# Two stacked residual self-attention layers, the first group-normalised, over 32 images

A Trainium2 kernel in raw Bass, and a series of changes to it. Each change is traced through the code, then its result is given.

The kernel unrolls every engine's stream over numbered slots; `Steps` tables give each image's loads, group norm and projections a slot relative to `start0(n)` and its stores one relative to `start1(n)`, and `LANES` gives attention tiles a slot in one of two lanes. PE scores a tile one slot ahead and attends it three slots later; ACT takes exponentials, DVE row maxima, inverses and tails, Pool lane 0's heads and tails, and SP issues loads, stores and the transposing `swing` DMAs. Operands are split into fp16 heads and tails in SBUF buffers that alternate by image, while PSUM holds `scores`, `mixed`, `bank_t` and `bank_w`. Counting semaphores order everything between engines, and each engine otherwise follows its own program order.

## The inputs

The reference program's inputs, by name, type and shape:

~~~text
x: float32 [32, 128, 32, 32]
L0_conv_gn_w: float32 [128]
L0_conv_gn_b: float32 [128]
L0_conv_qkv_w: float32 [384, 128]
L0_conv_qkv_b: float32 [384]
L0_conv_proj_w: float32 [128, 128]
L0_conv_proj_b: float32 [128]
L1_conv_Wq: float32 [16, 128]
L1_conv_bq: float32 [16]
L1_conv_Wk: float32 [16, 128]
L1_conv_bk: float32 [16]
L1_conv_Wv: float32 [128, 128]
L1_conv_bv: float32 [128]
L1_conv_gamma: float32 [1]
~~~

## The kernel

This version passes the check below. Parts that the changes do not touch are left out, as marked.

~~~python
from contextlib import ExitStack
import math
import concourse.bass as bass
from concourse import mybir
F32 = mybir.dt.float32
F16 = mybir.dt.float16
ALU = mybir.AluOpType
ACT = mybir.ActivationFunctionType
AX = mybir.AxisListType
IMAGES = 32
C = 128
N = 1024
HALF = 512
TILES = N // C
PER_HALF = TILES // 2
CQK = C // 8
GROUP = C // 32
EPS = 1e-5
W_UP = 64.0
P_UP = 4096.0
BN = 6
RING = 4
VW = C + 2
GN_STEPS = 7
ROOT_STEPS = 4
K_SIDE, Q_SIDE = 1, 0
PARTS = (K_SIDE, K_SIDE, Q_SIDE, Q_SIDE)
TURNED = (slice(0, C), slice(C, 2 * C))
X_BUFS = 3
PAIRED = 2
SWING, ATTEND, ADD = (1, 0), 3, 4
FIRST_SLOT = -16
SETUP_QK, SETUP_V, SETUP_FOLD, SETUP_QK1, SET_UP = -8, -5, -2, 1, 3
BIASED = -6
def start0(n):
    return n * TILES // 2 if n < PAIRED else (n - PAIRED // 2) * TILES
def start1(n):
    early = start0(PAIRED) + 1 + n * TILES
    return early if n < IMAGES - PAIRED else start1(IMAGES - PAIRED - 1) + TILES + (n - IMAGES + PAIRED) * TILES // 2
LAST_SLOT = start1(IMAGES - 1) + TILES // 2 + ADD
class Tile:
    def __init__(self, layer, n, t, lane, slot):
        self.layer, self.n, self.t, self.lane, self.slot = layer, n, t, lane, slot
        self.p = n % 2
def tiles_of_lane(lane):
    tiles = []
    for layer, start, paired in ((0, start0, range(PAIRED)), (1, start1, range(IMAGES - PAIRED, IMAGES))):
        for n in range(IMAGES):
            for t in range(TILES):
# ... lines 50 to 57 left out
LANES = [tiles_of_lane(lane) for lane in range(2)]
TILE_AT = [{tile.slot: tile for tile in tiles} for tiles in LANES]
class Steps:
    def __init__(self, *parts, first={}):
        steps = [(offset(n) if callable(offset) else start0(n) + offset, n, part)
                 for n in range(IMAGES) for part, offset in enumerate(first.get(n, parts))]
        steps.sort(key=lambda step: step[0])
        self.number = {step[1:]: i + 1 for i, step in enumerate(steps)}
        self.slots = {}
        for slot, n, part in steps:
            self.slots.setdefault(slot, []).append((Image(n), part))
    def at(self, slot):
        return self.slots.get(slot, [])
    def count(self, n, part):
        return self.number[n, part]
class Image:
    def __init__(self, n):
        self.n, self.p = n, n % 2
    def at_least(self, n):
        return self.n >= n
LOADS = Steps(-16)
LOADS_LEFT = -11
STATS = Steps(-12, -11, first={1: (-11, -11), 2: (-9, -8)})
GN = Steps(-10, -9, first={2: (-8, -7)})
ROOT, H_FULL = Steps(-8, first={1: (-9,), 2: (-6,)}), Steps(-7, first={1: (-8,), 2: (-5,)})
H_HEAD, H_TAIL = Steps(-7, first={2: (-5,)}), Steps(-6, first={1: (-7,), 2: (-4,)})
X_BIAS = Steps(-5, first={0: (0,), 1: (1,), 2: (0,), 3: (-4,)})
QK = Steps(-5, -4, -3, 0, first={0: (-5, -4, -3, -2), 1: (-4, -3, -2, -1), 2: (-4, -3, -2, 0)})
QK_SPLIT = Steps(-4, -3, -2, 1, first={0: (-5, -4, -3, -2), 1: (-3, -2, -1, 0), 2: (-3, -2, -1, 1)})
H_TAIL_FIRST = -6
V_SLOTS = {0: (-1, 0), 1: (-1, 0)}
QK1_SLOTS = {0: (6, 7), 1: (8, 11), IMAGES - 1: (10, 11)}
V1_SLOTS = {0: (8, 11), 1: (9, 10), IMAGES - 1: (13, 14)}
V, QK1, V1 = (0, 1), (2, 3), (4, 5)
W = Steps(1, 2, 11, 15, 12, 14,
          first={n: V_SLOTS.get(n, (1, 2)) + QK1_SLOTS.get(n, (11, 15)) + V1_SLOTS.get(n, (12, 14))
                 for n in (0, 1, IMAGES - 1)})
QK1_COPY = Steps(12, 16, first={n: tuple(slot + 1 for slot in QK1_SLOTS[n]) for n in QK1_SLOTS})
X1_BIAS = Steps(15, first={0: (9,), IMAGES - 1: (12,)})
STORE = Steps(lambda n: start1(n) + 9, lambda n: start1(n) + 13,
              first={n: (lambda n: start1(n) + 6, lambda n: start1(n) + 8)
                     for n in range(IMAGES - PAIRED, IMAGES)})
def every_slot(body, first, end=LAST_SLOT + 1):
    for slot in range(first, end):
        body(slot)
def build(nc, x, gn_w, gn_b, qkv_w, qkv_b, proj_w, proj_b, Wq, bq, Wk, bk, Wv, bv, gamma, out):
    ctx = ExitStack()
    with ctx:
        def sb(name, shape, dt=F32):
            return ctx.enter_context(nc.sbuf_tensor(name, shape, dt))
        def ps(name, shape):
            return ctx.enter_context(nc.psum_tensor(name, shape, F32))
        def sem(name):
            return ctx.enter_context(nc.semaphore(name))
# ... lines 112 to 145 left out
        h32 = sb("h32", [C, N])
        h_head = sb("h_head", [C, 2, N], F16)
        h_tail = sb("h_tail", [C, 2, N], F16)
        qk32 = sb("qk32", [C, 2, 2, HALF])
        qk_head = sb("qk_head", [C, 2, 2, N], F16)
        qk_tail = sb("qk_tail", [C, 2, 2, N], F16)
        v_head = sb("v_head", [C, 2, TILES, VW], F16)
        v_tail = sb("v_tail", [C, 2, TILES, C], F16)
        x1 = sb("x1", [C, 2, N])
        x1b = sb("x1b", [C, 2, N])
        qk1 = sb("qk1", [C, 2, 3, HALF], F16)
        qk1_masked = sb("qk1_masked", [C, HALF], F16)
        v1_head = sb("v1_head", [C, 2, TILES, VW], F16)
        v1_tail = sb("v1_tail", [C, 2, TILES, C], F16)
        y = sb("y", [C, 2, HALF])
        prob = sb("prob", [C, 2, N])
        rows = [sb(f"rows{l}", [C, 2, 2, N], F16) for l in range(2)]
        nmax = [sb(f"nmax{l}", [C, TILES]) for l in range(2)]
        ebias = sb("ebias", [C, TILES])
        rinv = [sb(f"rinv{l}", [C, TILES]) for l in range(2)]
        normal = [sb(f"normal{l}", [C, C]) for l in range(2)]
        pt = [sb(f"pt{l}", [C, RING, 2 * TILES, C], F16) for l in range(2)]
        scores = [ps(f"scores{l}", [C, N]) for l in range(2)]
        mixed = [ps(f"mixed{l}", [C, HALF]) for l in range(2)]
        bank_t, bank_w = (ps(f"bank_{b}", [C, HALF]) for b in "tw")
        w_qkv_loaded = sem("w_qkv_loaded")
        w_loaded = sem("w_loaded")
# ... lines 173 to 217 left out
        def swings(tile):
            return 16 * (tile.i // RING + 1)
        def qk_bank(im, j):
            if im.n == 0 and j in (1, 2):
                return scores[1][:, (j - 1) * HALF:j * HALF]
            return bank_t[:, :] if im.n else bank_w[:, :]
        def two_before(tile):
            return LANES[tile.lane][tile.i - 2] if tile.i >= 2 else None
        @block.sync
        def _(sp):
            col = lambda v: v.rearrange("(p a) -> p a", a=1)
            def load_x(im):
                if im.at_least(X_BUFS):
                    sp.wait_ge(x_biased, im.n - X_BUFS + 1)
                    sp.wait_ge(h32_done, im.n - X_BUFS + 1)
                    sp.wait_ge(h_head_done, im.n - X_BUFS + 1)
                sp.dma_start(x_raw[:, im.n % X_BUFS, :], x_img[im.n]).then_inc(x_loaded[im.n % X_BUFS], 16)
            def store_y(im, h):
                sp.wait_ge(y_done, im.n * TILES + PER_HALF * (h + 1))
                sp.dma_start(out_img[im.n, :, h * HALF:(h + 1) * HALF], y[:, h, :]).then_inc(y_stored[h], 16)
            def swing(tile):
# ... lines 239 to 244 left out
                sp.dma_start_transpose(pt[l][:, i % RING, :, :],
                                       rows[l][:, i % 2, :, :].rearrange("p s n -> p (s n)")
                                       ).then_inc(swung[l][i % RING], 16)
            def body(slot):
                for im, _ in LOADS.at(slot):
                    load_x(im)
                if tile := TILE_AT[0].get(slot - SWING[0]):
                    swing(tile)
                for im, h in STORE.at(slot):
                    store_y(im, h)
                if tile := TILE_AT[1].get(slot - SWING[1]):
                    swing(tile)
# ... lines 257 to 268 left out
            for h in range(2):
                sp.wait_ge(y_stored[h], 16 * IMAGES)
        @block.gpsimd
        def _(pool):
# ... lines 273 to 283 left out
            nc.gpsimd.affine_select(out=gm, in_=gm, compare_op=ALU.is_ge, fill=0.0, base=GROUP - 1,
                                    pattern=[[GROUP, C // GROUP], [0, GROUP]],
                                    channel_multiplier=-1).then_inc(consts_made, 1)
            nc.gpsimd.memset(v_head[:, :, :, C:VW], 1.0).then_inc(consts_made, 1)
            nc.gpsimd.memset(v1_head[:, :, :, C:VW], 1.0).then_inc(consts_made, 1)
            def stand_apart():
                pool.sem_inc(waited, 1)
            def head_row0(tile):
                pool.wait_ge(exped[0], tile.i + 1)
                stand_apart()
                if early := two_before(tile):
                    pool.wait_ge(swung[0][early.i % RING], swings(early))
                    stand_apart()
                nc.gpsimd.tensor_scalar(rows[0][:, tile.i % 2, 0, :], prob[:, tile.i % 2, :], 1.0, 1.0, ALU.mult,
                                        ALU.mult).then_inc(row_headed[0], 1)
            def tail_row0(tile):
                pool.wait_ge(row_headed[0], tile.i + 1)
                nc.gpsimd.tensor_tensor(rows[0][:, tile.i % 2, 1, :], prob[:, tile.i % 2, :],
                                        rows[0][:, tile.i % 2, 0, :], ALU.subtract).then_inc(row_tailed[0], 1)
            def gn_root_out(im):
                s = im.n * ROOT_STEPS
# ... lines 305 to 317 left out
                pool.wait_ge(gn_root, s + 3)
                nc.gpsimd.tensor_tensor(gs[:, 5:6], gnb[:, 0:1], gs[:, 7:8], ALU.subtract).then_inc(gn_root, 1)
            def h_full(im):
                pool.wait_ge(gn_root, im.n * ROOT_STEPS + ROOT_STEPS)
                stand_apart()
                nc.gpsimd.tensor_scalar(h32[:, :], x_raw[:, im.n % X_BUFS, :], gs[:, 4:5], gs[:, 5:6], ALU.mult,
                                        ALU.add).then_inc(h32_done, 1)
            def h_tail_out(im):
                pool.wait_ge(h_head_done, im.n + 1)
                pool.wait_ge(h32_done, im.n + 1)
                nc.gpsimd.tensor_tensor(h_tail[:, im.p, :], h32[:, :], h_head[:, im.p, :],
                                        ALU.subtract).then_inc(h_tail_done, 1)
            def x_bias(im):
                if im.n == 0:
                    pool.wait_ge(setup_dve, DVE_BIAS)
                if im.at_least(2):
                    pool.wait_ge(x1_done, im.n * TILES - TILES)
                    stand_apart()
                nc.gpsimd.tensor_scalar(xb[:, im.p, :], x_raw[:, im.n % X_BUFS, :], bias0[:, 0:1], 1.0, ALU.add,
                                        ALU.mult).then_inc(x_biased, 1)
            def x1_bias(im):
                pool.wait_ge(x1_done, im.n * TILES + TILES)
                stand_apart()
                if im.at_least(2):
                    pool.wait_ge(y_done, im.n * TILES - TILES)
                    stand_apart()
                nc.gpsimd.tensor_scalar(x1b[:, im.p, :], x1[:, im.p, :], gam_bv[:, 0:1], 1.0,
                                        ALU.add, ALU.mult).then_inc(x1_biased, 1)
            def qk_split(im, j):
                s, h = PARTS[j], j % 2
                part = (slice(None), im.p, s, slice(h * HALF, (h + 1) * HALF))
                pool.wait_ge(qk_out, QK.count(im.n, j))
                stand_apart()
                if im.n == 1 and j == 0:
                    pool.wait_ge(qk_tailed, 4)
                    stand_apart()
                nc.gpsimd.tensor_scalar(qk_head[part], qk32[:, s, h, :], 1.0, 1.0, ALU.mult,
                                        ALU.mult).then_inc(qk_headed, 1)
                pool.wait_ge(qk_headed, QK_SPLIT.count(im.n, j))
                nc.gpsimd.tensor_tensor(qk_tail[part], qk32[:, s, h, :], qk_head[part],
                                        ALU.subtract).then_inc(qk_tailed, 1)
            def body(slot):
                for im, _ in ROOT.at(slot):
                    gn_root_out(im)
                for im, _ in H_FULL.at(slot):
                    h_full(im)
                for im, _ in H_TAIL.at(slot):
                    if im.n:
                        h_tail_out(im)
                for im, _ in X1_BIAS.at(slot):
                    x1_bias(im)
                for im, _ in X_BIAS.at(slot):
                    x_bias(im)
                for im, j in QK_SPLIT.at(slot):
                    if im.n:
                        qk_split(im, j)
                if tile := TILE_AT[0].get(slot):
                    head_row0(tile)
                    tail_row0(tile)
            every_slot(body, FIRST_SLOT)
        @block.scalar
        def _(act):
            col = lambda v: v.rearrange("(p a) -> p a", a=1)
            def exponent0(tile):
                act.wait_ge(ebiased, tile.i + 1)
                if tile.i >= 2:
                    act.wait_ge(row_tailed[0], tile.i - 1)
                nc.scalar.activation(prob[:, tile.i % 2, :], scores[0][:, :], ACT.Exp,
                                     bias=ebias[:, tile.i % TILES:tile.i % TILES + 1], scale=1.0).then_inc(exped[0], 1)
            def exponent1(tile):
                act.wait_ge(maxed[1], tile.i + 1)
                nc.scalar.activation(scores[1][:, :], scores[1][:, :], ACT.Exp,
                                     bias=nmax[1][:, tile.i % TILES:tile.i % TILES + 1],
                                     scale=1.0).then_inc(exped[1], 1)
            def head_row1(tile):
                if early := two_before(tile):
                    act.wait_ge(swung[1][early.i % RING], swings(early))
                act.wait_ge(exped[1], tile.i + 1)
                nc.scalar.activation(rows[1][:, tile.i % 2, 0, :], scores[1][:, :], ACT.Copy,
                                     scale=P_UP).then_inc(row_headed[1], 1)
            def norm(tile):
                l = tile.lane
                act.wait_ge(inverted[l], tile.i + 1)
                nc.scalar.activation(normal[l][:, :], mixed[l][:, 0:C], ACT.Copy,
                                     scale=rinv[l][:, tile.i % TILES:tile.i % TILES + 1]).then_inc(normed[l], 1)
            def qk_copy_out(im, j):
                s, h = PARTS[j], j % 2
                act.wait_ge(qk_made, QK.count(im.n, j))
                if im.at_least(1):
                    act.wait_ge(qk_tailed, QK_SPLIT.count(im.n - 1, j))
                bias, scale = (b_q, C ** -0.5 / W_UP) if s == Q_SIDE else (b_k, 1.0 / W_UP)
                nc.scalar.activation(qk32[:, s, h, :], qk_bank(im, j), ACT.Identity, bias=bias[:, 0:1],
                                     scale=scale).then_inc(qk_out, 1)
            def qk1_mask_out(im, h):
                act.wait_ge(w_made, W.count(im.n, QK1[h]))
                nc.scalar.activation(qk1_masked[:, :], bank_w[:, :], ACT.Identity, bias=b1_masked[:, h:h + 1],
                                     scale=masks[:, h:h + 1]).then_inc(qk1_headed, 1)
            def qk1_copy(im, h):
                act.wait_ge(w_tailed, W.count(im.n, QK1[h]))
                queries, copy = ((slice(64, 128), slice(0, 64)), (slice(0, 64), slice(64, 128)))[h]
                nc.scalar.activation(qk1[copy, im.p, 2, :], qk1[queries, im.p, h, :],
                                     ACT.Copy).then_inc(qk1_copied, 1)
            def h_head_out(im):
                act.wait_ge(gn_root, im.n * ROOT_STEPS + ROOT_STEPS)
                if im.at_least(2):
                    act.wait_ge(w_made, W.count(im.n - 2, V[1]))
                nc.scalar.activation(h_head[:, im.p, :], x_raw[:, im.n % X_BUFS, :], ACT.Identity, bias=gs[:, 5:6],
                                     scale=gs[:, 4:5]).then_inc(h_head_done, 1)
            def v_head_out(im, h):
                act.wait_ge(w_made, W.count(im.n, V[h]))
                nc.scalar.activation(v_head[:, im.p, PER_HALF * h:PER_HALF * (h + 1), 0:C],
                                     bank_w[:, :].rearrange("p (t c) -> p t c", c=C), ACT.Copy,
                                     scale=1.0 / W_UP).then_inc(v_headed, 1)
            def v1_head_out(im, h):
                act.wait_ge(w_made, W.count(im.n, V1[h]))
                nc.scalar.activation(v1_head[:, im.p, PER_HALF * h:PER_HALF * (h + 1), 0:C],
                                     bank_w[:, :].rearrange("p (t c) -> p t c", c=C),
                                     ACT.Copy).then_inc(v1_headed, 1)
            def body(slot):
                for im, h in QK1_COPY.at(slot):
                    qk1_copy(im, h)
                if tile := TILE_AT[1].get(slot):
                    exponent1(tile)
                    head_row1(tile)
                if tile := TILE_AT[0].get(slot):
                    exponent0(tile)
                for im, part in W.at(slot):
                    if part in V:
                        v_head_out(im, part - V[0])
                    elif part in QK1:
                        qk1_mask_out(im, part - QK1[0])
                    else:
                        v1_head_out(im, part - V1[0])
                for im, j in QK.at(slot):
                    qk_copy_out(im, j)
                for im, _ in H_HEAD.at(slot):
                    h_head_out(im)
                for lane in range(2):
                    if tile := TILE_AT[lane].get(slot - ATTEND):
                        norm(tile)
            act.dma_start(gnw[:, :], col(gn_w)).then_inc(gn_loaded, 16)
            act.dma_start(gnb[:, :], col(gn_b)).then_inc(gn_loaded, 16)
            for dst, src in ((b_q, col(qkv_b[0:C])), (b_k, col(qkv_b[C:2 * C])),
                             (b_v, col(qkv_b[2 * C:3 * C])), (b_proj, col(proj_b)), (b1_v, col(bv)),
                             (gam, col(gamma).partition_broadcast(C))):
                act.dma_start(dst[:, :], src).then_inc(b_loaded, 16)
            act.wait_ge(consts_made, 8)
            nc.scalar.activation(warm[:, :], minus_half[:, :], ACT.Exp)
            every_slot(body, FIRST_SLOT, BIASED)
            act.wait_ge(b_loaded, 16 * B_LOADS)
            act.wait_ge(setup_dve, DVE_B_Q)
            every_slot(body, BIASED, SET_UP)
            act.wait_ge(b1_loaded, 16 * B1_LOADS)
            act.wait_ge(setup_dve, DVE_ALL)
            every_slot(body, SET_UP)
        @block.vector
        def _(dve):
            def row_max(tile):
                l = tile.lane
                dve.wait_ge(scored[l], tile.i + 1)
                nc.vector.reduce_max(nmax[l][:, tile.i % TILES:tile.i % TILES + 1], scores[l][:, :], AX.X,
                                     negate=True).then_inc(maxed[l], 1)
            def exp_bias(tile):
                at = slice(tile.i % TILES, tile.i % TILES + 1)
                dve.wait_ge(maxed[0], tile.i + 1)
                nc.vector.tensor_scalar(ebias[:, at], nmax[0][:, at], math.log(P_UP), 1.0,
                                        ALU.add, ALU.mult).then_inc(ebiased, 1)
            def invert(tile):
                l = tile.lane
                dve.wait_ge(attended[l], tile.i + 1)
                nc.vector.reciprocal(rinv[l][:, tile.i % TILES:tile.i % TILES + 1],
                                     mixed[l][:, C:C + 1]).then_inc(inverted[l], 1)
            def tail_row1(tile):
                dve.wait_ge(row_headed[1], tile.i + 1)
                nc.vector.scalar_tensor_tensor(out=rows[1][:, tile.i % 2, 1, :], in0=scores[1][:, :], scalar=P_UP,
                                               in1=rows[1][:, tile.i % 2, 0, :], op0=ALU.mult,
                                               op1=ALU.subtract).then_inc(row_tailed[1], 1)
            def x1_out(tile):
                n, t, cols = tile.n, tile.t, slice(tile.t * C, (tile.t + 1) * C)
                if t == 0:
                    dve.wait_ge(x_biased, n + 1)
                    if n >= 2:
                        dve.wait_ge(x1_biased, n - 1)
                nc.vector.tensor_tensor(x1[:, tile.p, cols], bank_t[:, TURNED[tile.lane]], xb[:, tile.p, cols],
                                        ALU.add).then_inc(x1_done, 1)
# ... lines 503 to 520 left out
            def gn_second(im):
# ... lines 522 to 527 left out
                nc.vector.tensor_copy(gs[:, 0:1], mean).then_inc(gn_dve, 1)
                nc.vector.tensor_tensor(gs[:, 1:2], mv[:, 0:1], mean, ALU.subtract).then_inc(gn_dve, 1)
                dve.wait_ge(gn_dve, s + 5)
                nc.vector.tensor_scalar(gs[:, 2:3], gs[:, 1:2], gs[:, 1:2], mv[:, 1:2],
                                        ALU.mult, ALU.add).then_inc(gn_dve, 1)
            def gn_third(im):
                dve.wait_ge(gn_pe, im.n * 2 + 2)
                nc.vector.tensor_scalar(gs[:, 6:7], bank_t[:, 1:2], EPS, 1.0, ALU.add,
                                        ALU.mult).then_inc(gn_dve, 1)
            def qk1_tail_out(im, h):
                dve.wait_ge(qk1_headed, im.n * 2 + h + 1)
                nc.vector.scalar_tensor_tensor(out=qk1[:, im.p, h, :], in0=bank_w[:, :], scalar=b1_qk[:, h:h + 1],
                                               in1=qk1_masked[:, :], op0=ALU.add,
                                               op1=ALU.subtract).then_inc(w_tailed, 1)
            def v_tail_out(im, h):
                dve.wait_ge(v_headed, im.n * 2 + h + 1)
                ts = slice(PER_HALF * h, PER_HALF * (h + 1))
                nc.vector.scalar_tensor_tensor(out=v_tail[:, im.p, ts, :],
                                               in0=bank_w[:, :].rearrange("p (t c) -> p t c", c=C),
                                               scalar=1.0 / W_UP, in1=v_head[:, im.p, ts, 0:C], op0=ALU.mult,
                                               op1=ALU.subtract).then_inc(w_tailed, 1)
            def v1_tail_out(im, h):
                dve.wait_ge(v1_headed, im.n * 2 + h + 1)
                ts = slice(PER_HALF * h, PER_HALF * (h + 1))
                nc.vector.tensor_tensor(v1_tail[:, im.p, ts, :], bank_w[:, :].rearrange("p (t c) -> p t c", c=C),
                                        v1_head[:, im.p, ts, 0:C], ALU.subtract).then_inc(w_tailed, 1)
            def h_tail_first():
                dve.wait_ge(h_head_done, 1)
                dve.wait_ge(h32_done, 1)
                nc.vector.tensor_tensor(h_tail[:, 0, :], h32[:, :], h_head[:, 0, :],
                                        ALU.subtract).then_inc(h_tail_done, 1)
            def qk_split_first(j):
                s, h = PARTS[j], j % 2
                part = (slice(None), 0, s, slice(h * HALF, (h + 1) * HALF))
                dve.wait_ge(qk_out, j + 1)
                nc.vector.tensor_copy(qk_head[part], qk32[:, s, h, :]).then_inc(qk_headed, 1)
                dve.wait_ge(qk_headed, j + 1)
                nc.vector.tensor_tensor(qk_tail[part], qk32[:, s, h, :], qk_head[part],
                                        ALU.subtract).then_inc(qk_tailed, 1)
            def setup_qk():
                dve.wait_ge(setup_pe, 2)
                for i, j in enumerate((K_SIDE, Q_SIDE)):
                    turned_w = mixed[0][:, j * C:(j + 1) * C]
                    nc.vector.tensor_scalar(w_head[:, j, :], turned_w, W_UP, 1.0,
                                            ALU.mult, ALU.mult).then_inc(setup_dve, 1)
                    dve.wait_ge(setup_dve, 2 * i + 1)
                    nc.vector.scalar_tensor_tensor(out=w_tail[:, j, :], in0=turned_w, scalar=W_UP,
                                                   in1=w_head[:, j, :], op0=ALU.mult,
                                                   op1=ALU.subtract).then_inc(setup_dve, 1)
                dve.wait_ge(b_loaded, 16 * B_LOADS)
                nc.vector.tensor_scalar(b_q[:, :], b_q[:, :], C ** -0.5, 1.0, ALU.mult,
                                        ALU.mult).then_inc(setup_dve, 1)
            def setup_v():
                dve.wait_ge(setup_pe, 4)
                nc.vector.tensor_copy(w_vproj_t[:, :], mixed[1][:, 0:C]).then_inc(setup_dve, 1)
                nc.vector.tensor_scalar(w1_v_t[:, :], mixed[1][:, C:2 * C], gam[:, 0:1], 1.0, ALU.mult,
                                        ALU.mult).then_inc(setup_dve, 1)
            def setup_fold():
                dve.wait_ge(setup_pe, 7)
                nc.vector.tensor_scalar(w_head[:, 2, :], mixed[1][:, 2 * C:3 * C], W_UP, 1.0,
                                        ALU.mult, ALU.mult).then_inc(setup_dve, 1)
                dve.wait_ge(setup_dve, DVE_FOLD - 1)
                nc.vector.scalar_tensor_tensor(out=w_tail[:, 2, :], in0=mixed[1][:, 2 * C:3 * C],
                                               scalar=W_UP, in1=w_head[:, 2, :], op0=ALU.mult,
                                               op1=ALU.subtract).then_inc(setup_dve, 1)
                nc.vector.tensor_tensor(bias0[:, :], mixed[0][:, 3 * C:3 * C + 1], b_proj[:, :],
                                        ALU.add).then_inc(setup_dve, 1)
                nc.vector.tensor_tensor(gam_bv[:, :], gam[:, :], b1_v[:, :], ALU.mult).then_inc(setup_dve, 1)
            def setup_qk1():
                for h in range(2):
                    for r in range(8):
                        src = 2 * C + (CQK if (r < 4) == (h == 0) else 0)
                        done = nc.vector.tensor_copy(w1_qk_t[:, h, r * CQK:(r + 1) * CQK],
                                                     mixed[0][:, src:src + CQK])
                done.then_inc(setup_dve, 1)
                dve.wait_ge(consts_made, 8)
                low, high = ident[:, 0:64], ident[:, 64:128]
                odd = lambda v: v.rearrange("p (g e) -> p g e", e=32)[:, :, CQK:2 * CQK]
                for j, cells in enumerate((odd(low), high[:, 32:64], low[:, 32:64], odd(high))):
                    axes = AX.XY if j in (0, 3) else AX.X
                    nc.vector.tensor_reduce(mask_parts[:, j:j + 1], cells, axes, ALU.add).then_inc(setup_dve, 1)
                dve.wait_ge(setup_dve, DVE_QK1 + 4)
                for h in range(2):
                    nc.vector.tensor_tensor(masks[:, h:h + 1], mask_parts[:, 2 * h:2 * h + 1],
                                            mask_parts[:, 2 * h + 1:2 * h + 2], ALU.add).then_inc(setup_dve, 1)
                dve.wait_ge(setup_dve, DVE_QK1 + 6)
                dve.wait_ge(b1_loaded, 16 * B1_LOADS)
                for h in range(2):
                    nc.vector.tensor_tensor(b1_masked[:, h:h + 1], masks[:, h:h + 1], b1_qk[:, h:h + 1],
                                            ALU.mult).then_inc(setup_dve, 1)
            def body(slot):
                if tile := TILE_AT[1].get(slot):
                    row_max(tile)
                if tile := TILE_AT[0].get(slot):
                    row_max(tile)
                    exp_bias(tile)
                added = [lane[slot - ADD] for lane in TILE_AT if slot - ADD in lane]
                for tile in added:
                    dve.wait_ge(turned[tile.lane], tile.i + 1)
                for tile in added:
                    (x1_out, y_out)[tile.layer](tile)
                if tile := TILE_AT[1].get(slot):
                    tail_row1(tile)
                for lane in TILE_AT:
                    if tile := lane.get(slot - ATTEND):
                        invert(tile)
                for im, part in W.at(slot):
                    if part in V:
                        v_tail_out(im, part - V[0])
                    elif part in QK1:
                        qk1_tail_out(im, part - QK1[0])
                    else:
                        v1_tail_out(im, part - V1[0])
                for im, h in STATS.at(slot):
                    gn_first(im, h)
                if slot == H_TAIL_FIRST:
                    h_tail_first()
                for im, step in GN.at(slot):
                    (gn_second, gn_third)[step](im)
                for im, j in QK_SPLIT.at(slot):
                    if im.n == 0:
                        qk_split_first(j)
            every_slot(body, FIRST_SLOT, SETUP_QK)
            setup_qk()
            every_slot(body, SETUP_QK, SETUP_V)
            setup_v()
            every_slot(body, SETUP_V, SETUP_FOLD)
            setup_fold()
            every_slot(body, SETUP_FOLD, SETUP_QK1)
            setup_qk1()
            every_slot(body, SETUP_QK1)
        @block.tensor
        def _(pe):
            mm = nc.tensor.matmul
            def split_product(dst, a_head, a_tail, b_head, b_tail, start=True, stop=True):
                mm(dst, a_head, b_head, start=start, stop=False)
                mm(dst, a_head, b_tail, start=False, stop=False)
                return mm(dst, a_tail, b_head, start=False, stop=stop)
            def scores_free(tile):
                if tile.i:
                    pe.wait_ge((exped[0], row_tailed[1])[tile.lane], tile.i)
            def score0(tile, h):
                p, t, into = tile.p, tile.t, scores[tile.lane]
                if h == 0:
                    scores_free(tile)
                    if t % PER_HALF < 2:
                        pe.wait_ge(qk_tailed, max(QK_SPLIT.count(tile.n, j) for j in range(3 if t < PER_HALF else 4)))
                ns, cols = slice(t * C, (t + 1) * C), slice(h * HALF, (h + 1) * HALF)
                done = split_product(into[:, cols],
                                     qk_head[:, p, Q_SIDE, ns], qk_tail[:, p, Q_SIDE, ns],
                                     qk_head[:, p, K_SIDE, cols], qk_tail[:, p, K_SIDE, cols])
                if h == 1:
                    done.then_inc(scored[tile.lane], 1)
            def score1(tile):
                n, p, t, into = tile.n, tile.p, tile.t, scores[tile.lane]
                scores_free(tile)
                if t < 2:
                    pe.wait_ge(qk1_copied, n * 2 + 2)
                half, ns = t // PER_HALF, slice((t % PER_HALF) * C, (t % PER_HALF + 1) * C)
                for h, low in enumerate((slice(0, 64), slice(64, 128))):
                    queries = half if h != half else 2
                    done = mm(into[:, h * HALF:(h + 1) * HALF], qk1[low, p, queries, ns],
                              qk1[low, p, h, :], start=True, stop=True)
                done.then_inc(scored[tile.lane], 1)
            def attend(tile):
                l, i, p = tile.lane, tile.i, tile.p
                r = i % RING
                vh, vt = ((v_head, v_tail), (v1_head, v1_tail))[tile.layer]
                pe.wait_ge(swung[l][r], swings(tile))
                if tile.t < 2:
                    pe.wait_ge(w_tailed, W.count(tile.n, (V, V1)[tile.layer][1]))
                if i:
                    pe.wait_ge(normed[l], i)
                for m in range(TILES):
                    head, tail = pt[l][:, r, m, :], pt[l][:, r, TILES + m, :]
                    mm(mixed[l][:, 0:C + 1], head, vh[:, p, m, 0:C + 1], start=(m == 0), stop=False)
                    mm(mixed[l][:, 0:C], head, vt[:, p, m, :], start=False, stop=False)
                    done = mm(mixed[l][:, 0:C + 1], tail, vh[:, p, m, 0:C + 1], start=False,
                              stop=(m == TILES - 1))
                done.then_inc(attended[l], 1)
            def adds_done(slot):
                for lane in TILE_AT:
                    if tile := lane.get(slot - ADD):
                        pe.wait_ge((x1_done, y_done)[tile.layer], tile.n * TILES + tile.t + 1)
            def evicted_here(slot):
                for im, j in QK.at(slot):
                    pe.wait_ge(qk_out, QK.count(im.n, j))
                for im, step in GN.at(slot):
                    pe.wait_ge(gn_dve, im.n * GN_STEPS + 6 + step)
            def back(tile):
                l = tile.lane
                pe.wait_ge(normed[l], tile.i + 1)
                nc.tensor.transpose(bank_t[:, TURNED[l]], normal[l][:, :], ident[:, :]).then_inc(turned[l], 1)
            def bank_t_read():
                if made["qk"]:
                    pe.wait_ge(qk_out, made["qk"])
                if made["gn"]:
                    pe.wait_ge(gn_dve, made["gn"])
            made = {"qk": 0, "gn": 0, "w": 0}
            def bank_w_read():
                if made["w"]:
                    pe.wait_ge(w_tailed, made["w"])
                made["w"] += 1
            def qk_project(im, j):
# ... lines 732 to 743 left out
            def v_project(im, h):
# ... lines 745 to 750 left out
                for j in range(PER_HALF):
                    ns = slice((PER_HALF * h + j) * C, (PER_HALF * h + j + 1) * C)
                    done = split_product(bank_w[:, j * C:(j + 1) * C], h_head[:, im.p, ns],
                                         h_tail[:, im.p, ns], w_head[:, 2, :], w_tail[:, 2, :])
                done.then_inc(w_made, 1)
            def qk1_project(im, h):
                pe.wait_ge(x1_done, im.n * TILES + PER_HALF * (h + 1))
                bank_w_read()
                mm(bank_w[:, :], w1_qk_t[:, h, :], x1[:, im.p, h * HALF:(h + 1) * HALF],
                   start=True, stop=True).then_inc(w_made, 1)
            def v1_project(im, h):
                pe.wait_ge(x1_done, im.n * TILES + PER_HALF * (h + 1))
                bank_w_read()
                for j in range(PER_HALF):
                    ns = slice((PER_HALF * h + j) * C, (PER_HALF * h + j + 1) * C)
                    done = mm(bank_w[:, j * C:(j + 1) * C], x1[:, im.p, ns], w1_v_t[:, :],
                              start=True, stop=True)
                done.then_inc(w_made, 1)
            def gn_product(im, step):
                bank_t_read()
                if step == 0:
                    if im.n == 0:
                        pe.wait_ge(consts_made, 6)
                    pe.wait_ge(gn_dve, im.n * GN_STEPS + 3)
                    src = mv[:, 0:1]
                else:
                    pe.wait_ge(gn_dve, im.n * GN_STEPS + 6)
                    src = gs[:, 2:3]
                made["gn"] = im.n * GN_STEPS + 6 + step
                mm(bank_t[:, step:step + 1], group_mean[:, :], src, start=True,
                   stop=True).then_inc(gn_pe, 1)
            def setup_turns():
                pe.wait_ge(w_qkv_loaded, 16 * 3)
                pe.wait_ge(consts_made, 8)
                for j in range(2):
                    nc.tensor.transpose(mixed[0][:, j * C:(j + 1) * C], w_qkv[:, j, :],
                                        ident[:, :]).then_inc(setup_pe, 1)
                pe.wait_ge(w_loaded, 16 * W_LOADS)
                nc.tensor.transpose(mixed[1][:, 0:C], w_proj[:, :], ident[:, :]).then_inc(setup_pe, 1)
                nc.tensor.transpose(mixed[1][:, C:2 * C], w1_v[:, :], ident[:, :]).then_inc(setup_pe, 1)
                pe.wait_ge(setup_dve, DVE_QK)
                nc.tensor.transpose(mixed[0][:, 2 * C:2 * C + 2 * CQK], w1_qk[:, :],
                                    ident[0:2 * CQK, 0:2 * CQK]).then_inc(setup_pe, 1)
            def setup_fold():
                pe.wait_ge(setup_dve, DVE_V)
                pe.wait_ge(b_loaded, 16 * B_LOADS)
                mm(mixed[1][:, 2 * C:3 * C], w_qkv[:, 2, :], w_vproj_t[:, :], start=True,
                   stop=True).then_inc(setup_pe, 1)
                mm(mixed[0][:, 3 * C:3 * C + 1], w_vproj_t[:, :], b_v[:, :], start=True,
                   stop=True).then_inc(setup_pe, 1)
            def body(slot):
                here = [lane.get(slot - ATTEND) for lane in TILE_AT]
                for tile in here:
                    if tile:
                        attend(tile)
                for im, part in W.at(slot):
                    if part in V:
                        v_project(im, part - V[0])
                    elif part in QK1:
                        qk1_project(im, part - QK1[0])
                    else:
                        v1_project(im, part - V1[0])
                adds_done(slot)
                for im, j in QK.at(slot):
                    qk_project(im, j)
                for im, step in GN.at(slot):
                    gn_product(im, step)
                first, second = (lane.get(slot + 1) for lane in TILE_AT)
                if first and first.layer == 0:
                    score0(first, 0)
                elif first:
                    score1(first)
                if second and second.layer == 1:
                    score1(second)
                elif second:
                    score0(second, 0)
                    score0(second, 1)
                if first and first.layer == 0:
                    score0(first, 1)
                evicted_here(slot)
                for tile in here:
                    if tile:
                        back(tile)
            every_slot(body, FIRST_SLOT, SETUP_QK)
            setup_turns()
            every_slot(body, SETUP_QK, SETUP_FOLD)
            setup_fold()
            every_slot(body, SETUP_FOLD, SET_UP)
            pe.wait_ge(setup_dve, DVE_ALL)
            every_slot(body, SET_UP)
_INS = ['x', 'L0_conv_gn_w', 'L0_conv_gn_b', 'L0_conv_qkv_w', 'L0_conv_qkv_b', 'L0_conv_proj_w',
        'L0_conv_proj_b', 'L1_conv_Wq', 'L1_conv_bq', 'L1_conv_Wk', 'L1_conv_bk', 'L1_conv_Wv',
        'L1_conv_bv', 'L1_conv_gamma']
def kernel(**inputs):
    import numpy as _np
    import concourse.bacc as _bacc
    from concourse import mybir as _mybir
    from concourse.bass_utils import run_bass_kernel_spmd as _run
    nc = _bacc.Bacc("TRN2", target_bir_lowering=False, num_devices=1)
    arrays, args = {}, []
    for name in _INS:
        a = _np.ascontiguousarray(inputs[name])
        arrays[f"in_{name}_dram"] = a
        args.append(nc.dram_tensor(f"in_{name}_dram", a.shape, _mybir.dt.from_np(a.dtype), kind="ExternalInput").ap())
    out = nc.dram_tensor("out_dram", inputs['x'].shape, _mybir.dt.float32, kind="ExternalOutput").ap()
# ... lines 856 to 859 left out
~~~

## The check

Each version is built for the chip and then run in the instruction-level simulator with its race detector on. The run must end, and the outputs must be finite and agree with the reference within bounds. A version can fail by a data race (a PSUM bank conflict among them), a semaphore race, a deadlock, NaN or inf, wrong values, a read of memory that it has not written, or a refusal by the build. The simulator fills memory that was never written with NaN and refuses most reads of bytes that still belong to an earlier tile.

## Change 1, to the kernel above

~~~diff
--- before.py
+++ after.py
@@ -27,6 +27,7 @@
 PARTS = (K_SIDE, K_SIDE, Q_SIDE, Q_SIDE)
 TURNED = (slice(0, C), slice(C, 2 * C))
 X_BUFS = 3
+V1_BUFS = 3
 PAIRED = 2
 SWING, ATTEND, ADD = (1, 0), 3, 4
 FIRST_SLOT = -16
@@ -75,24 +76,26 @@
         self.n, self.p = n, n % 2
     def at_least(self, n):
         return self.n >= n
-LOADS = Steps(-16)
+LOADS = Steps(-21, first={0: (-16,), 1: (-16,), 2: (-16,), 3: (-16,), 4: (-18,)})
 LOADS_LEFT = -11
-STATS = Steps(-12, -11, first={1: (-11, -11), 2: (-9, -8)})
-GN = Steps(-10, -9, first={2: (-8, -7)})
-ROOT, H_FULL = Steps(-8, first={1: (-9,), 2: (-6,)}), Steps(-7, first={1: (-8,), 2: (-5,)})
-H_HEAD, H_TAIL = Steps(-7, first={2: (-5,)}), Steps(-6, first={1: (-7,), 2: (-4,)})
+STATS = Steps(-19, -16, first={0: (-12, -11), 1: (-11, -11), 2: (-9, -8), 3: (-12, -11), 4: (-16, -16)})
+GN = Steps(-15, -14, first={0: (-10, -9), 1: (-10, -9), 2: (-8, -7), 3: (-10, -9)})
+ROOT = Steps(-13, first={0: (-8,), 1: (-9,), 2: (-6,), 3: (-8,)})
+H_FULL = Steps(-9, first={0: (-7,), 1: (-8,), 2: (-5,), 3: (-7,)})
+H_HEAD = Steps(-11, first={0: (-7,), 1: (-7,), 2: (-5,), 3: (-7,)})
+H_TAIL = Steps(-6, first={1: (-7,), 2: (-4,)})
 X_BIAS = Steps(-5, first={0: (0,), 1: (1,), 2: (0,), 3: (-4,)})
 QK = Steps(-5, -4, -3, 0, first={0: (-5, -4, -3, -2), 1: (-4, -3, -2, -1), 2: (-4, -3, -2, 0)})
 QK_SPLIT = Steps(-4, -3, -2, 1, first={0: (-5, -4, -3, -2), 1: (-3, -2, -1, 0), 2: (-3, -2, -1, 1)})
 H_TAIL_FIRST = -6
-V_SLOTS = {0: (-1, 0), 1: (-1, 0)}
+V_SLOTS = {0: (-1, 0), 1: (-1, 0), 2: (1, 2)}
 QK1_SLOTS = {0: (6, 7), 1: (8, 11), IMAGES - 1: (10, 11)}
 V1_SLOTS = {0: (8, 11), 1: (9, 10), IMAGES - 1: (13, 14)}
 V, QK1, V1 = (0, 1), (2, 3), (4, 5)
-W = Steps(1, 2, 11, 15, 12, 14,
-          first={n: V_SLOTS.get(n, (1, 2)) + QK1_SLOTS.get(n, (11, 15)) + V1_SLOTS.get(n, (12, 14))
-                 for n in (0, 1, IMAGES - 1)})
-QK1_COPY = Steps(12, 16, first={n: tuple(slot + 1 for slot in QK1_SLOTS[n]) for n in QK1_SLOTS})
+W = Steps(-4, 0, 9, 14, 10, 15,
+          first={n: V_SLOTS.get(n, (-4, 0)) + QK1_SLOTS.get(n, (9, 14)) + V1_SLOTS.get(n, (10, 15))
+                 for n in (0, 1, 2, IMAGES - 1)})
+QK1_COPY = Steps(10, 15, first={n: tuple(slot + 1 for slot in QK1_SLOTS[n]) for n in QK1_SLOTS})
 X1_BIAS = Steps(15, first={0: (9,), IMAGES - 1: (12,)})
 STORE = Steps(lambda n: start1(n) + 9, lambda n: start1(n) + 13,
               first={n: (lambda n: start1(n) + 6, lambda n: start1(n) + 8)
@@ -155,8 +158,8 @@
         x1b = sb("x1b", [C, 2, N])
         qk1 = sb("qk1", [C, 2, 3, HALF], F16)
         qk1_masked = sb("qk1_masked", [C, HALF], F16)
-        v1_head = sb("v1_head", [C, 2, TILES, VW], F16)
-        v1_tail = sb("v1_tail", [C, 2, TILES, C], F16)
+        v1_head = sb("v1_head", [C, V1_BUFS, TILES, VW], F16)
+        v1_tail = sb("v1_tail", [C, V1_BUFS, TILES, C], F16)
         y = sb("y", [C, 2, HALF])
         prob = sb("prob", [C, 2, N])
         rows = [sb(f"rows{l}", [C, 2, 2, N], F16) for l in range(2)]
@@ -430,7 +433,7 @@
                                      scale=1.0 / W_UP).then_inc(v_headed, 1)
             def v1_head_out(im, h):
                 act.wait_ge(w_made, W.count(im.n, V1[h]))
-                nc.scalar.activation(v1_head[:, im.p, PER_HALF * h:PER_HALF * (h + 1), 0:C],
+                nc.scalar.activation(v1_head[:, im.n % V1_BUFS, PER_HALF * h:PER_HALF * (h + 1), 0:C],
                                      bank_w[:, :].rearrange("p (t c) -> p t c", c=C),
                                      ACT.Copy).then_inc(v1_headed, 1)
             def body(slot):
@@ -549,8 +552,8 @@
             def v1_tail_out(im, h):
                 dve.wait_ge(v1_headed, im.n * 2 + h + 1)
                 ts = slice(PER_HALF * h, PER_HALF * (h + 1))
-                nc.vector.tensor_tensor(v1_tail[:, im.p, ts, :], bank_w[:, :].rearrange("p (t c) -> p t c", c=C),
-                                        v1_head[:, im.p, ts, 0:C], ALU.subtract).then_inc(w_tailed, 1)
+                nc.vector.tensor_tensor(v1_tail[:, im.n % V1_BUFS, ts, :], bank_w[:, :].rearrange("p (t c) -> p t c", c=C),
+                                        v1_head[:, im.n % V1_BUFS, ts, 0:C], ALU.subtract).then_inc(w_tailed, 1)
             def h_tail_first():
                 dve.wait_ge(h_head_done, 1)
                 dve.wait_ge(h32_done, 1)
@@ -693,6 +696,7 @@
                 l, i, p = tile.lane, tile.i, tile.p
                 r = i % RING
                 vh, vt = ((v_head, v_tail), (v1_head, v1_tail))[tile.layer]
+                b = (p, tile.n % V1_BUFS)[tile.layer]
                 pe.wait_ge(swung[l][r], swings(tile))
                 if tile.t < 2:
                     pe.wait_ge(w_tailed, W.count(tile.n, (V, V1)[tile.layer][1]))
@@ -700,9 +704,9 @@
                     pe.wait_ge(normed[l], i)
                 for m in range(TILES):
                     head, tail = pt[l][:, r, m, :], pt[l][:, r, TILES + m, :]
-                    mm(mixed[l][:, 0:C + 1], head, vh[:, p, m, 0:C + 1], start=(m == 0), stop=False)
-                    mm(mixed[l][:, 0:C], head, vt[:, p, m, :], start=False, stop=False)
-                    done = mm(mixed[l][:, 0:C + 1], tail, vh[:, p, m, 0:C + 1], start=False,
+                    mm(mixed[l][:, 0:C + 1], head, vh[:, b, m, 0:C + 1], start=(m == 0), stop=False)
+                    mm(mixed[l][:, 0:C], head, vt[:, b, m, :], start=False, stop=False)
+                    done = mm(mixed[l][:, 0:C + 1], tail, vh[:, b, m, 0:C + 1], start=False,
                               stop=(m == TILES - 1))
                 done.then_inc(attended[l], 1)
             def adds_done(slot):
~~~

This change issues loads, group-norm steps and layer-0 V projections earlier for later images, shifts the layer-1 projections, and gives v1_head and v1_tail three buffers indexed by im.n % V1_BUFS. Two things are to be checked: whether load_x's waits at the new slots can be met without a swing queued behind them, and whether attend finishes with each v_head, v_tail, v1_head and v1_tail buffer before its rewrite.

On SP a slot issues `LOADS` first, then lane 0's swing for `slot - SWING[0]`, then lane 1's. `load_x` of image 4 stands at 24 - 18 = slot 6 and awaits `x_biased` 2, raised by Pool in `start0(1) + 1` = slot 5. Ahead of that, slot 4's `head_row0` awaits the swing of lane 0's slot-2 tile, issued in SP slot 3. Images 5 and 6 load in slots 11 and 19 against `x_bias` in 8 and 12; from image 7 it is 8n - 29 against 8n - 37. No awaited step has its swing behind the load.

Each v write follows a projection's `w_made`. The Trainium skill's TensorE page says matmuls complete in program order, so attends issued ahead of a projection have finished. Layer 0 of image n-2 is last attended at 8n - 14 and `v_project` starts at 8n - 12; images 2 and 3 project from slots 9 and 12, after attends ending in 6 and 10. In layer 1, image n-3 is last attended at 8n - 5 and `v1_project` starts at 8n + 2, image 31 at 253 against 243. Every buffer is free when rewritten.

Verdict: it passes the check.

Result: the version passed the check.

## Change 2, to the kernel above

~~~diff
--- before.py
+++ after.py
@@ -30,7 +30,7 @@
 PAIRED = 2
 SWING, ATTEND, ADD = (1, 0), 3, 4
 FIRST_SLOT = -16
-SETUP_QK, SETUP_V, SETUP_FOLD, SETUP_QK1, SET_UP = -8, -5, -2, 1, 3
+SETUP_QK, SETUP_V, SETUP_FOLD, SETUP_QK1, SET_UP = -8, -5, (0, 1), 2, 3
 BIASED = -6
 def start0(n):
     return n * TILES // 2 if n < PAIRED else (n - PAIRED // 2) * TILES
@@ -77,20 +77,20 @@
         return self.n >= n
 LOADS = Steps(-16)
 LOADS_LEFT = -11
-STATS = Steps(-12, -11, first={1: (-11, -11), 2: (-9, -8)})
+STATS = Steps(-12, -11, first={1: (-11, -11), 2: (-9, -9)})
 GN = Steps(-10, -9, first={2: (-8, -7)})
 ROOT, H_FULL = Steps(-8, first={1: (-9,), 2: (-6,)}), Steps(-7, first={1: (-8,), 2: (-5,)})
 H_HEAD, H_TAIL = Steps(-7, first={2: (-5,)}), Steps(-6, first={1: (-7,), 2: (-4,)})
-X_BIAS = Steps(-5, first={0: (0,), 1: (1,), 2: (0,), 3: (-4,)})
-QK = Steps(-5, -4, -3, 0, first={0: (-5, -4, -3, -2), 1: (-4, -3, -2, -1), 2: (-4, -3, -2, 0)})
-QK_SPLIT = Steps(-4, -3, -2, 1, first={0: (-5, -4, -3, -2), 1: (-3, -2, -1, 0), 2: (-3, -2, -1, 1)})
+X_BIAS = Steps(-5, first={0: (2,), 1: (1,), 2: (0,), 3: (-4,)})
+QK = Steps(-5, -4, -3, 0, first={0: (-5, -4, -3, -1), 1: (-4, -3, -2, -1), 2: (-4, -3, -2, 0)})
+QK_SPLIT = Steps(-4, -3, -2, 1, first={0: (-5, -4, -3, -1), 1: (-3, -2, -1, 0), 2: (-3, -2, -1, 1)})
 H_TAIL_FIRST = -6
-V_SLOTS = {0: (-1, 0), 1: (-1, 0)}
+V_SLOTS = {0: (1, 2), 1: (-1, 0)}
 QK1_SLOTS = {0: (6, 7), 1: (8, 11), IMAGES - 1: (10, 11)}
-V1_SLOTS = {0: (8, 11), 1: (9, 10), IMAGES - 1: (13, 14)}
+V1_SLOTS = {0: (10, 11), 1: (9, 10), IMAGES - 1: (13, 14)}
 V, QK1, V1 = (0, 1), (2, 3), (4, 5)
-W = Steps(1, 2, 11, 15, 12, 14,
-          first={n: V_SLOTS.get(n, (1, 2)) + QK1_SLOTS.get(n, (11, 15)) + V1_SLOTS.get(n, (12, 14))
+W = Steps(0, 1, 11, 15, 12, 14,
+          first={n: V_SLOTS.get(n, (0, 1)) + QK1_SLOTS.get(n, (11, 15)) + V1_SLOTS.get(n, (12, 14))
                  for n in (0, 1, IMAGES - 1)})
 QK1_COPY = Steps(12, 16, first={n: tuple(slot + 1 for slot in QK1_SLOTS[n]) for n in QK1_SLOTS})
 X1_BIAS = Steps(15, first={0: (9,), IMAGES - 1: (12,)})
@@ -434,13 +434,16 @@
                                      bank_w[:, :].rearrange("p (t c) -> p t c", c=C),
                                      ACT.Copy).then_inc(v1_headed, 1)
             def body(slot):
-                for im, h in QK1_COPY.at(slot):
-                    qk1_copy(im, h)
                 if tile := TILE_AT[1].get(slot):
                     exponent1(tile)
                     head_row1(tile)
                 if tile := TILE_AT[0].get(slot):
                     exponent0(tile)
+                for im, h in QK1_COPY.at(slot):
+                    qk1_copy(im, h)
+                for lane in range(2):
+                    if tile := TILE_AT[lane].get(slot - ATTEND):
+                        norm(tile)
                 for im, part in W.at(slot):
                     if part in V:
                         v_head_out(im, part - V[0])
@@ -452,9 +455,6 @@
                     qk_copy_out(im, j)
                 for im, _ in H_HEAD.at(slot):
                     h_head_out(im)
-                for lane in range(2):
-                    if tile := TILE_AT[lane].get(slot - ATTEND):
-                        norm(tile)
             act.dma_start(gnw[:, :], col(gn_w)).then_inc(gn_loaded, 16)
             act.dma_start(gnb[:, :], col(gn_b)).then_inc(gn_loaded, 16)
             for dst, src in ((b_q, col(qkv_b[0:C])), (b_k, col(qkv_b[C:2 * C])),
@@ -618,6 +618,13 @@
             def body(slot):
                 if tile := TILE_AT[1].get(slot):
                     row_max(tile)
+                for im, part in W.at(slot - 1):
+                    if part in V:
+                        v_tail_out(im, part - V[0])
+                    elif part in QK1:
+                        qk1_tail_out(im, part - QK1[0])
+                    else:
+                        v1_tail_out(im, part - V1[0])
                 if tile := TILE_AT[0].get(slot):
                     row_max(tile)
                     exp_bias(tile)
@@ -651,9 +658,9 @@
             setup_qk()
             every_slot(body, SETUP_QK, SETUP_V)
             setup_v()
-            every_slot(body, SETUP_V, SETUP_FOLD)
+            every_slot(body, SETUP_V, SETUP_FOLD[1])
             setup_fold()
-            every_slot(body, SETUP_FOLD, SETUP_QK1)
+            every_slot(body, SETUP_FOLD[1], SETUP_QK1)
             setup_qk1()
             every_slot(body, SETUP_QK1)
         @block.tensor
@@ -816,26 +823,23 @@
                 for im, step in GN.at(slot):
                     gn_product(im, step)
                 first, second = (lane.get(slot + 1) for lane in TILE_AT)
-                if first and first.layer == 0:
-                    score0(first, 0)
-                elif first:
-                    score1(first)
-                if second and second.layer == 1:
-                    score1(second)
-                elif second:
-                    score0(second, 0)
-                    score0(second, 1)
-                if first and first.layer == 0:
-                    score0(first, 1)
-                evicted_here(slot)
+                for tile in (second, first):
+                    if tile and tile.layer == 1:
+                        score1(tile)
+                for tile in (second, first):
+                    if tile and tile.layer == 0:
+                        score0(tile, 0)
+                        score0(tile, 1)
+                if any(here):
+                    evicted_here(slot)
                 for tile in here:
                     if tile:
                         back(tile)
             every_slot(body, FIRST_SLOT, SETUP_QK)
             setup_turns()
-            every_slot(body, SETUP_QK, SETUP_FOLD)
+            every_slot(body, SETUP_QK, SETUP_FOLD[0])
             setup_fold()
-            every_slot(body, SETUP_FOLD, SET_UP)
+            every_slot(body, SETUP_FOLD[0], SET_UP)
             pe.wait_ge(setup_dve, DVE_ALL)
             every_slot(body, SET_UP)
 _INS = ['x', 'L0_conv_gn_w', 'L0_conv_gn_b', 'L0_conv_qkv_w', 'L0_conv_qkv_b', 'L0_conv_proj_w',
~~~

This change moves the fold setup and several early projections, reorders the scalar and tensor bodies, makes evicted_here conditional, and adds a loop over W.at(slot - 1) to the vector body. Two things are to be checked: whether each W step raises w_tailed exactly once, from bank_w contents that are still its own, and whether load_x of image 3 can pass its x_biased wait with image 0's x_bias at slot 2.

The diff adds a loop over `W.at(slot - 1)` to DVE's body and keeps the loop over `W.at(slot)`. Each W step is thus evicted twice, in its own slot and the next, and raises `w_tailed` twice. Image 0's V steps stand in slots 1 and 2. DVE slot 1 runs `v_tail_out(0, 0)` and brings `w_tailed` to 1. That satisfies `bank_w_read` for `v_project(0, 1)` in PE slot 2, whose matmuls rewrite bank_w. In DVE slot 2 the added loop runs `v_tail_out(0, 0)` again; its only wait, `v_headed` 1, was met in slot 1.

Nothing orders this second read of bank_w against PE's writes. The tensor is 512 fp32 wide, one 2 KiB bank, and the Trainium skill's PSUM page says such an overlap in one bank and quadrant is not arbitrated. The repeat also lifts `w_tailed` to 2 before `v_tail_out(0, 1)`, but the collision comes first.

At the second place, `load_x` of image 3 stands in SP slot 0, and `x_bias` of image 0 in Pool slot 2. Ahead of it are `head_row0` of tiles 0 and 1, where `two_before` is None, so that wait needs no swing. The unordered bank_w read decides.

Verdict: it fails with a data race.

Result: the version failed with a data race.

~~~text
PsumBankConflict: PSUM bank conflict (core 0): DVE READ(bank_w) and the earlier PE WRITE(bank_w) both use PSUM bank 7, partitions 0-31, and nothing orders them: the earlier instruction is PE instruction #91 and engine DVE is only synchronized with PE instructions through #73. Two engines may not access one 2048-byte PSUM bank within the same 32-partition quadrant at the same time, reads included and whether or not their bytes overlap (here partitions 0-127 on PE and 0-127 on DVE): the bank is one single-ported RAM per partition and the hardware does not arbitrate. On trn2 the NEFF runs to completion and NRT reports TRAINIUM_NC_ERROR_TYPE_PSUM_COLLISION (NRT_EXEC_COMPLETED_WITH_ERR, code 1004), a colliding read can return corrupted data and a colliding Activation or DVE write is mostly dropped; measured for every pairing of a PE write, an Activation read or write and a DVE read or write in one block, clean across quadrants and across banks. Order the two with a semaphore wait, or put them on different banks. (neuron-cc's scheduler fences such pairs, in a pass concourse does not run; Tile serializes the accesses to each PSUM bank.)
[cut]
~~~

## Change 3, on top of change 1

~~~diff
--- before.py
+++ after.py
@@ -704,9 +704,9 @@
                     pe.wait_ge(normed[l], i)
                 for m in range(TILES):
                     head, tail = pt[l][:, r, m, :], pt[l][:, r, TILES + m, :]
-                    mm(mixed[l][:, 0:C + 1], head, vh[:, b, m, 0:C + 1], start=(m == 0), stop=False)
-                    mm(mixed[l][:, 0:C], head, vt[:, b, m, :], start=False, stop=False)
-                    done = mm(mixed[l][:, 0:C + 1], tail, vh[:, b, m, 0:C + 1], start=False,
+                    mm(mixed[l][:, 0:C + 1], head, vh[:, p, m, 0:C + 1], start=(m == 0), stop=False)
+                    mm(mixed[l][:, 0:C], head, vt[:, p, m, :], start=False, stop=False)
+                    done = mm(mixed[l][:, 0:C + 1], tail, vh[:, p, m, 0:C + 1], start=False,
                               stop=(m == TILES - 1))
                 done.then_inc(attended[l], 1)
             def adds_done(slot):
~~~

This change makes the three matmuls in attend index vh and vt with p instead of b, for both layers. Two things are to be checked: whether layer-1 tiles read the v1_head and v1_tail buffers that v1_head_out and v1_tail_out filled for the same image, and whether no later image's write to the buffer being read can overlap these matmuls.

`v1_head_out` and `v1_tail_out` fill buffer `im.n % V1_BUFS`, while the matmuls now read buffer p = n % 2. For layer 0 `b` equals p, and for images 0 and 1 of layer 1 the two agree. Image 2's layer-1 tiles take slots 25 to 32, attended in 28 to 35. They read buffer 0, which holds image 0's values and later image 3's, while image 2's lie in buffer 2. These bytes are written, so this alone gives wrong values.

Image 3 has 3 % 3 = 0 and rewrites buffer 0 in its V1 slots 26 and 31. In slot 31 DVE's W loop writes `v1_tail[:, 0, 4:8, :]`. PE's attend in slot 32, of the tile from slot 29, reads all eight blocks. Its `normed` wait reaches ACT's `norm` of slot 31, which awaits DVE's `invert`. In slot 31 `adds_done` and `scores_free` await the adds and `tail_row1`. All of these stand ahead of DVE's W loop, and `evicted_here(31)` has no QK or GN step. Its `w_tailed` wait applies only to `tile.t < 2`. At m = 4 the read of v_tail's layer-1 twin, v1_tail, has no order against DVE's write and races.

Verdict: it fails with a data race.

Result: the version failed with a data race.

~~~text
RaceCondition: Single-core race (core 0)
READ(v1_tail) without proper synchronization with prior op WRITE(v1_tail) which is DVE instruction #359, but this READ is only synchronized with DVE instructions through #358.
Prior Instruction I-10836 : DVE TensorTensor wait:S[v1_headed]>=8 out=[dt.float16@v1_tail_set+512:[[3072, 128], [1, 512]]] in=[dt.float32@bank_w_set:[[512, 128], [1, 512]], dt.float16@v1_head_set+520:[[3120, 128], [130, 4], [1, 128]]] op=AluOpType.subtract  update:S[w_tailed]++1
Current Instruction I-17858 :  PE Matmult out=[dt.float32@mixed1_set:[[512, 128], [1, 128]]] in=[dt.float16@v1_tail_set+512:[[3072, 128], [1, 128]], dt.float16@pt1_set+512:[[8192, 128], [1, 128]]] start_tensor_calc=False stop_tensor_calc=False tile_size=(128, 128) tile_position=(0, 0) 
  F
~~~

## Change 4, to the kernel above

This one passes the check and is taken as given; later changes start from it.

~~~diff
--- before.py
+++ after.py
@@ -30,7 +30,7 @@
 PAIRED = 2
 SWING, ATTEND, ADD = (1, 0), 3, 4
 FIRST_SLOT = -16
-SETUP_QK, SETUP_V, SETUP_FOLD, SETUP_QK1, SET_UP = -8, -5, -2, 1, 3
+SETUP_QK, SETUP_V, SETUP_FOLD, SETUP_QK1, SET_UP = -8, -5, (0, 1), 2, 3
 BIASED = -6
 def start0(n):
     return n * TILES // 2 if n < PAIRED else (n - PAIRED // 2) * TILES
@@ -77,15 +77,15 @@
         return self.n >= n
 LOADS = Steps(-16)
 LOADS_LEFT = -11
-STATS = Steps(-12, -11, first={1: (-11, -11), 2: (-9, -8)})
+STATS = Steps(-12, -11, first={1: (-11, -11), 2: (-9, -9)})
 GN = Steps(-10, -9, first={2: (-8, -7)})
 ROOT, H_FULL = Steps(-8, first={1: (-9,), 2: (-6,)}), Steps(-7, first={1: (-8,), 2: (-5,)})
 H_HEAD, H_TAIL = Steps(-7, first={2: (-5,)}), Steps(-6, first={1: (-7,), 2: (-4,)})
-X_BIAS = Steps(-5, first={0: (0,), 1: (1,), 2: (0,), 3: (-4,)})
-QK = Steps(-5, -4, -3, 0, first={0: (-5, -4, -3, -2), 1: (-4, -3, -2, -1), 2: (-4, -3, -2, 0)})
-QK_SPLIT = Steps(-4, -3, -2, 1, first={0: (-5, -4, -3, -2), 1: (-3, -2, -1, 0), 2: (-3, -2, -1, 1)})
+X_BIAS = Steps(-5, first={0: (2,), 1: (1,), 2: (0,), 3: (-4,)})
+QK = Steps(-5, -4, -3, 0, first={0: (-5, -4, -3, 0), 1: (-4, -3, -2, -1), 2: (-4, -3, -2, 0)})
+QK_SPLIT = Steps(-4, -3, -2, 1, first={0: (-5, -4, -3, 0), 1: (-3, -2, -1, 0), 2: (-3, -2, -1, 1)})
 H_TAIL_FIRST = -6
-V_SLOTS = {0: (-1, 0), 1: (-1, 0)}
+V_SLOTS = {1: (-1, 0)}
 QK1_SLOTS = {0: (6, 7), 1: (8, 11), IMAGES - 1: (10, 11)}
 V1_SLOTS = {0: (8, 11), 1: (9, 10), IMAGES - 1: (13, 14)}
 V, QK1, V1 = (0, 1), (2, 3), (4, 5)
@@ -651,9 +651,9 @@
             setup_qk()
             every_slot(body, SETUP_QK, SETUP_V)
             setup_v()
-            every_slot(body, SETUP_V, SETUP_FOLD)
+            every_slot(body, SETUP_V, SETUP_FOLD[1])
             setup_fold()
-            every_slot(body, SETUP_FOLD, SETUP_QK1)
+            every_slot(body, SETUP_FOLD[1], SETUP_QK1)
             setup_qk1()
             every_slot(body, SETUP_QK1)
         @block.tensor
@@ -827,15 +827,16 @@
                     score0(second, 1)
                 if first and first.layer == 0:
                     score0(first, 1)
-                evicted_here(slot)
+                if any(here):
+                    evicted_here(slot)
                 for tile in here:
                     if tile:
                         back(tile)
             every_slot(body, FIRST_SLOT, SETUP_QK)
             setup_turns()
-            every_slot(body, SETUP_QK, SETUP_FOLD)
+            every_slot(body, SETUP_QK, SETUP_FOLD[0])
             setup_fold()
-            every_slot(body, SETUP_FOLD, SET_UP)
+            every_slot(body, SETUP_FOLD[0], SET_UP)
             pe.wait_ge(setup_dve, DVE_ALL)
             every_slot(body, SET_UP)
 _INS = ['x', 'L0_conv_gn_w', 'L0_conv_gn_b', 'L0_conv_qkv_w', 'L0_conv_qkv_b', 'L0_conv_proj_w',
~~~

## Change 5, on top of change 4

~~~diff
--- before.py
+++ after.py
@@ -827,8 +827,7 @@
                     score0(second, 1)
                 if first and first.layer == 0:
                     score0(first, 1)
-                if any(here):
-                    evicted_here(slot)
+                evicted_here(slot)
                 for tile in here:
                     if tile:
                         back(tile)
~~~

This change calls evicted_here in every slot again, including slots that have no attend. Two things are to be checked: whether the qk_out and gn_dve counts awaited at the end of such a slot can be reached without tensor work queued behind the wait, and whether the setup_pe and setup_dve exchange around the two setup_fold functions completes with these waits in place.

Slots below 3 have no attend. Around the setup they await: slot 0, `qk_out` 4 and 5 and `gn_dve` 20; slot 1, `qk_out` 6 and `gn_dve` 21; slot 2, `qk_out` 7. Each belongs to a step PE issued earlier in that slot. ACT's copies stand behind exponentials of tiles that PE scored one slot earlier, and their `qk_tailed` counts 1 to 3 come from DVE slots -5 to -3. In slot 2 `head_row1` awaits lane 1's first swing, behind `load_x` of image 3 on SP and so behind `x_bias` in Pool slot 2. That needs Pool's work of slots 0 and 1, image 2's ROOT steps in slot 2, which follow the GN steps of slots 0 and 1, and `setup_dve`, nothing from PE slot 3.

`setup_turns` raises `setup_pe` to 5 ahead of PE slot -8, so DVE's `setup_v`, awaiting 4, passes ahead of slot -5. PE's `setup_fold` awaits `DVE_V` and raises `setup_pe` to 7 ahead of slot 0. Slot 0's `gn_dve` 20 comes from DVE slot 0, in front of DVE's `setup_fold`. Slot 1's 21 comes from behind it, and the 7 it awaits is already issued. `setup_qk1` awaits no PE count, so `DVE_ALL` arrives before slot 3.

Verdict: it passes the check.

Result: the version passed the check.
